# A change to a kernel

A Trainium2 kernel in raw Bass. Each change is traced through the code before it is run; then its result is given, and at the end why.

## The inputs

The reference program's inputs, by name, type and shape:

~~~text
x: float32 [8, 256, 512]
ctx_2048: float32 [8, 256, 512]
mask_BxS2_ff1: float32 [8, 256]
L0_xattn_Wq: float32 [512, 512]
L0_xattn_bq: float32 [512]
L0_xattn_Wk: float32 [512, 512]
L0_xattn_bk: float32 [512]
L0_xattn_Wv: float32 [512, 512]
L0_xattn_bv: float32 [512]
L0_xattn_Wqf: float32 [64, 32]
L0_xattn_Wkf: float32 [64, 32]
L0_xattn_Wo: float32 [512, 512]
L0_xattn_bo: float32 [512]
L0_ffn_w_gate: float32 [2048, 512]
L0_ffn_w_up: float32 [2048, 512]
L0_ffn_w_down: float32 [512, 2048]
L0_ffn_subln_weight: float32 [2048]
~~~

## The kernel

This version passes the check below.

~~~python
from contextlib import ExitStack
import numpy as np
import concourse.bass as bass
from concourse import mybir
from concourse.alu_op_type import AluOpType as ALU
ACT = mybir.ActivationFunctionType
F32 = mybir.dt.float32
F32R = mybir.dt.float32r
BF16 = mybir.dt.bfloat16
AX_X = mybir.AxisListType.X
RADD = bass.bass_isa.ReduceOp.add
P = 128
NB = 8
T = 256
H = 512
KC = H // P
NP = 8
FI = 2048
HF = FI // 2
VW = 66
VP = 68
NT = NB * T // P
MAGIC = 12582912.0
class Plan:
    def __init__(self):
        self.steps = []
        self.index = {}
    def add(self, lane, name, cost, waits, fn, dma=None):
        waits = [w for w in waits if w]
        for w in waits:
            assert w in self.index, (name, w)
        assert name not in self.index, name
        self.index[name] = len(self.steps)
        self.steps.append((lane, name, cost, waits, fn, dma))
        return name
    def queues(self):
        n = len(self.steps)
        users = [[] for _ in range(n)]
        missing = [0] * n
        due = [0.0] * n
        lanes = {}
        for i, (lane, _, _, waits, _, _) in enumerate(self.steps):
            lanes.setdefault(lane, []).append(i)
            ws = {self.index[w] for w in waits}
            missing[i] = len(ws)
            for w in ws:
                users[w].append(i)
        need = [1e9] * n
        t = 0.0
        for i in lanes["pe"]:
            need[i] = t
            t += self.steps[i][2]
        for i in reversed(range(n)):
            _, _, cost, _, _, dma = self.steps[i]
            for u in users[i]:
                need[i] = min(need[i], need[u] - cost - (0.1 if dma is None else 2.0))
        open_ = {lane: [i for i in q if not missing[i]] for lane, q in lanes.items()}
        head = 0
        free = {lane: 1.9 if lane == "act" else 0.0 for lane in lanes}
        out = {lane: [] for lane in lanes}
        moved = 0.0
        for _ in range(n):
            best = None
            for lane, q in open_.items():
                if lane == "pe":
                    if head < len(lanes["pe"]) and not missing[lanes["pe"][head]]:
                        i = lanes["pe"][head]
                    else:
                        continue
                elif q:
                    i = min(q, key=lambda j: (max(due[j], free[lane] + 0.2), need[j], j))
                else:
                    continue
                t = max(due[i], free[lane])
                if best is None or (t, i) < best[:2]:
                    best = (t, i, lane)
            t, i, lane = best
            if lane == "pe":
                head += 1
            else:
                open_[lane].remove(i)
            _, name, cost, _, _, dma = self.steps[i]
            out[lane].append(i)
            if dma is None:
                free[lane] = t + cost
                end = t + cost + 0.1
            else:
                free[lane] = t + 0.1
                moved = max(moved, t + 1.3) + cost
                end = moved + 1.2
            for u in users[i]:
                missing[u] -= 1
                due[u] = max(due[u], end)
                if not missing[u] and self.steps[u][0] != "pe":
                    open_[self.steps[u][0]].append(u)
        return out
    def emit(self, nc, block, sems, dma_sems):
        order = self.queues()
        wanted = {w for s in self.steps for w in s[3]}
        at = {}
        for lane, q in order.items():
            count = 0
            for i in q:
                _, name, _, _, _, dma = self.steps[i]
                if dma is None:
                    if name in wanted:
                        count += 1
                        at[name] = (sems[lane], count)
        issued = {}
        for lane, q in order.items():
            for i in q:
                _, name, _, _, _, dma = self.steps[i]
                if dma is not None:
                    issued[dma] = issued.get(dma, 0) + 16
                    at[name] = (dma_sems[dma], issued[dma])
        def run(lane, eng):
            seen = {}
            for i in order.get(lane, []):
                _, name, _, waits, fn, dma = self.steps[i]
                need = {}
                for w in waits:
                    s, v = at[w]
                    if need.get(s, (0, None))[0] < v:
                        need[s] = (v, w)
                for s, (v, _) in need.items():
                    if seen.get(s, 0) < v:
                        eng.wait_ge(s, v)
                        seen[s] = v
                last = fn(eng)
                if dma is not None:
                    last.then_inc(dma_sems[dma], 16)
                elif name in at:
                    last.then_inc(sems[lane], 1)
        block.tensor(lambda e: run("pe", e))
        block.scalar(lambda e: run("act", e))
        block.vector(lambda e: run("dve", e))
        block.gpsimd(lambda e: run("pool", e))
        def sync(e):
            run("sp", e)
            e.wait_ge(dma_sems["out"], issued["out"])
        block.sync(sync)
def xattn_bitffn_kernel(nc, x_d, ctx_d, wk_d, wv_d, wq_d, wo_d, feat_d, small_d, bv_d, bo_d, g_d, wg_d, wu_d, wd_d, out_d):
    pl = Plan()
    add = pl.add
    dma_names = ["xqT0", "xqT1", "xqT2", "yqT0", "yqT1", "yqT2", "yqT3"]
    with ExitStack() as es:
        def sb(name, shape, dt):
            return es.enter_context(nc.sbuf_tensor(name, shape, dt))
        ps = es.enter_context(nc.psum_tensor("ps", [P, 8, 512], F32))
        wqh = sb("wqh", [P, KC, H], F32R)
        wql = sb("wql", [P, KC, H], F32R)
        woh = sb("woh", [P, KC, H], F32R)
        wol = sb("wol", [P, KC, H], F32R)
        fth = sb("fth", [P, 512], F32R)
        ftl = sb("ftl", [P, 512], F32R)
        tern = [sb(n, [P, 4 * FI], BF16) for n in ("tg", "tu", "td")]
        kvc = sb("kvc", [P, NB, NP, 33], F32)
        g_b = sb("g_b", [P, FI], F32)
        bo_b = sb("bo_b", [P, H], F32)
        small = sb("small", [P, 152], F32)
        eye, bq, bk, mask = small[:, 0:128], small[:, 128:132], small[:, 132:136], small[:, 136:152]
        xs = sb("xs", [P, NT, H], F32)
        qoh = sb("qoh", [P, 1024], F32R)
        qol = sb("qol", [P, 1024], F32R)
        xn = sb("xn", [P, 2, H], F32)
        cm = sb("cm", [P, 2], F32)
        wsum = sb("wsum", [P, 12], F32)
        wst = sb("wst", [P, 16], F32)
        st = sb("st", [P, 2, NT, 6], F32)
        mv = sb("mv", [P, 2, NT, 2], F32)
        lnv = sb("lnv", [P, 2, NT], F32)
        rstd = sb("rstd", [P, 2, NT], F32)
        tk = sb("tk", [P, 18, NT], F32)
        dn = sb("dn", [P, 2, 16], F32)
        rd = sb("rd", [P, 2, 16], F32)
        AM, SXI, SX, SX3, CC, C2, S0, S1, SS, VE, RS, CRS, M0, M1, MX, SYI, SO, KK = range(18)
        sy = sb("sy", [P, NT], F32)
        top = es.enter_context(ExitStack())
        aph = top.enter_context(nc.sbuf_tensor("aph", [P, 2048], F32R))
        apl = top.enter_context(nc.sbuf_tensor("apl", [P, 2048], F32R))
        with ExitStack() as early:
            def sbk(name, shape, dt):
                return early.enter_context(nc.sbuf_tensor(name, shape, dt))
            craw = sbk("craw", [P, 2, KC * T], F32)
            wkh = sbk("wkh", [P, KC, H], F32R)
            wkl = sbk("wkl", [P, KC, H], F32R)
            kp = sbk("kp", [P, 2, 1024], F32)
            vt = sbk("vt", [P, 4, NP, VP], F32)
            bv_b = bo_b
            fraw = kp[:, 0, 0:512]
        def sbt(name, shape, dt):
            return top.enter_context(nc.sbuf_tensor(name, shape, dt))
        kvh = sbt("kvh", [P, NP, VW], F32R)
        kvl = sbt("kvl", [P, NP, VW], F32R)
        rb = sbt("rb", [P, HF], F32)
        zb = sbt("zb", [P, 4, HF], F32)
        yqb = sbt("yqb", [P, FI], BF16)
        yqT2 = sbt("yqT", [P, 2, 16, P], BF16)
        xq32 = sbt("xq32", [P, H], F32)
        xqb = sbt("xqb", [P, H], BF16)
        xqT = sbt("xqT", [P, 3, KC, P], BF16)
        top.close()
        yqTe = sb("yqTe", [P, 2, 16, P], BF16)
        rbe = sb("rbe", [P, HF], F32)
        LATE = NT - 2
        def yqT(i):
            return yqTe[:, i - LATE, :, :] if i >= LATE else yqT2[:, i % 2, :, :]
        def f32(ap):
            return ap.bitcast(F32)
        def dma(name, mb, waits, out, in_, sem):
            if sem not in dma_names:
                dma_names.append(sem)
            return add("sp", name, 2.9 * mb, waits, lambda e: e.dma_start(out, in_), sem)
        def mm(name, cost, waits, out, lhsT, rhs, start, stop):
            return add("pe", name, cost, waits, lambda e: e.matmul(out, lhsT, rhs, start=start, stop=stop))
        def act(name, cost, waits, out, in_, func, **kw):
            return add("act", name, cost, waits, lambda e: e.activation(out, in_, func, **kw))
        def tt(lane, name, cost, waits, out, a, b, op):
            return add(lane, name, cost, waits, lambda e: e.tensor_tensor(out, a, b, op))
        def ts(lane, name, cost, waits, out, a, s1, s2, op0, op1):
            return add(lane, name, cost, waits, lambda e: e.tensor_scalar(out, a, s1, s2, op0, op1))
        def stt(name, cost, waits, out, a, s, b, op0, op1):
            return add("dve", name, cost, waits, lambda e: e.scalar_tensor_tensor(out, a, s, b, op0, op1))
        def recip(name, cost, waits, out, a):
            return add("dve", name, cost, waits, lambda e: e.reciprocal(out, a))
        def products(tag, cost, waits, out, left, right, first=True, last=True):
            (lh, ll), (rh, rl) = left, right
            mm(tag + ".0", cost, waits, out, lh, rh, first, False)
            mm(tag + ".1", cost, [], out, lh, rl, False, False)
            return mm(tag + ".2", cost, [], out, ll, rh, False, last)
        add("pool", "cm0", 0.05, [], lambda e: e.memset(cm[:, 0:1], MAGIC))
        add("pool", "cm1", 0.05, [], lambda e: e.memset(cm[:, 1:2], -0.5))
        add("pool", "ones", 0.2, [], lambda e: e.memset(vt[:, :, :, 32:34], 1.0))
        slot = [xs[:, 4 * s:4 * s + 4, :].rearrange("p a b -> p (a b)") for s in range(4)]
        slot_user = [[], [], [], []]
        def load_slot(name, s, src):
            return dma(name, 1.0, slot_user[s], slot[s], src, f"slot{s}")
        def split(tag, s, n, hi, lo, loads, war=()):
            w = FI // n
            slot_user[s] = []
            for h in range(n):
                c = slice(w * h, w * h + w)
                waits = [loads[h % len(loads)], *war]
                hh = act(f"{tag}.hi{h}", 0.06 + w * 8.7e-4, waits, hi[:, c], slot[s][:, c], ACT.Copy)
                slot_user[s].append(tt("dve", f"{tag}.lo{h}", 0.07 + w * 1.04e-3, [hh] + waits, lo[:, c], slot[s][:, c], f32(hi[:, c]), ALU.subtract))
            return slot_user[s]
        def flat(t):
            return t[:, :, :].rearrange("p a b -> p (a b)")
        bank_user = {b: [] for b in range(8)}
        listed = []
        turn = [0]
        end1 = "at1.7.2"
        def ctx_load(b, n=1):
            w = KC * T // n
            for h in range(n):
                c = slice(w * h, w * h + w)
                dma(f"ctx{b}.in{h}", 0.5 / n, ctx_lo[b - 2] if b > 1 else [], craw[:, b % 2, c], ctx_d[b][:, c], f"ctx{b % 2}.{h}")
        def ctx_split(b, n=1):
            war = [f"v{b - 2}.1.3.2"] if b > 1 else []
            w = KC * T // n
            ctx_lo[b] = []
            for h in range(n):
                o = slice(w * h, w * h + w)
                c = slice(1024 * (b % 2) + w * h, 1024 * (b % 2) + w * h + w)
                act(f"ctx{b}.hi{h}", 0.06 + w * 8.7e-4, [f"ctx{b}.in{h}"] + war, aph[:, c], craw[:, b % 2, o], ACT.Copy)
                ctx_lo[b].append(tt("dve", f"ctx{b}.lo{h}", 0.07 + w * 1.04e-3, [f"ctx{b}.in{h}", f"ctx{b}.hi{h}"] + war, apl[:, c], craw[:, b % 2, o], f32(aph[:, c]), ALU.subtract))
        ctx_lo = {}
        cw = [slice(H * c, H * c + H) for c in range(KC)]
        def load_piece(c):
            dma(f"Wk.in{c}", 0.25, [], slot[0][:, cw[c]], wk_d[:, cw[c]], f"Wk{c}")
        def load_values(c):
            dma(f"Wv.in{c}", 0.25, [], slot[1][:, cw[c]], wv_d[:, cw[c]], f"Wv{c}")
        ctx_load(0, 2)
        for c in range(KC):
            load_piece(c)
        dma("small", 0.1, [], small[:, :], small_d, "small")
        dma("feat", 0.25, [], fraw, feat_d, "feat")
        for c in range(KC):
            load_values(c)
        dma("bv", 0.25, [], bv_b[:, :], bv_d, "bv")
        ctx_load(1)
        load_slot("Wq", 2, wq_d)
        ctx_split(0, 2)
        Wk_lo = split("Wk", 0, KC, flat(wkh), flat(wkl), [f"Wk.in{c}" for c in range(KC)])
        act("feat.hi", 0.52, ["feat"], fth[:, :], fraw, ACT.Copy)
        tt("dve", "feat.lo", 0.6, ["feat.hi"], ftl[:, :], fraw, f32(fth[:, :]), ALU.subtract)
        Wv_lo = split("Wv", 1, KC, flat(woh), flat(wol), [f"Wv.in{c}" for c in range(KC)])
        Wq_lo = split("Wq", 2, 2, flat(wqh), flat(wql), ["Wq"])
        dma("g", 1.0, [], g_b[:, :], g_d, "g")
        raw_d = [wg_d, wu_d, wd_d]
        chunk_slot = [3, 0, 1, 2]
        def ternary_load(w):
            for c in range(4):
                s = chunk_slot[c]
                ld = load_slot(f"w{w}.{c}", s, raw_d[w][:, c * 2048:c * 2048 + 2048])
                act(f"w{w}.{c}.abs", 1.85, [ld], tern[w][:, c * 2048:c * 2048 + 2048], slot[s], ACT.Abs, accum_out=wsum[:, 4 * w + c:4 * w + c + 1])
        def ternary(w):
            q = 4 * w
            add("dve", f"w{w}.sum", 0.07, [f"w{w}.{c}.abs" for c in range(4)],
                lambda e: e.tensor_reduce(wst[:, q:q + 1], wsum[:, q:q + 4], AX_X, ALU.add))
            add("pool", f"w{w}.all", 0.4, [f"w{w}.sum"],
                lambda e: e.partition_all_reduce(wst[:, q + 1:q + 2], wst[:, q:q + 1], P, RADD))
            ts("pool", f"w{w}.mean", 0.25, [f"w{w}.all"], wst[:, q + 2:q + 3], wst[:, q + 1:q + 2], 1.0 / (FI * H), 1e-5, ALU.mult, ALU.max)
            recip(f"w{w}.scale", 0.07, [f"w{w}.mean"], wst[:, q + 3:q + 4], wst[:, q + 2:q + 3])
            for c in range(4):
                s = chunk_slot[c]
                t = tern[w][:, c * 2048:c * 2048 + 2048]
                act(f"w{w}.{c}.fma", 1.95, [f"w{w}.scale", f"w{w}.{c}.abs", "cm0"], slot[s], slot[s], ACT.Identity, scale=wst[:, q + 3:q + 4], bias=cm[:, 0:1])
                ts("dve", f"w{w}.{c}.min", 1.13, [f"w{w}.{c}.fma"], t, slot[s], MAGIC, 1.0, ALU.subtract, ALU.min)
                slot_user[s] = [f"w{w}.{c}.min"]
                add("dve", f"w{w}.{c}.tern", 0.6, [f"w{w}.{c}.min"], lambda e, t=t: e.tensor_scalar(t, t, -1.0, None, ALU.max))
        Mg, Mu, Md = wst[:, 2:3], wst[:, 6:7], wst[:, 10:11]
        CW = wst[:, 12:13]
        def biased(tag, oqs, outs, k, bias):
            for oq, src in zip(oqs, outs):
                act(f"{tag}.{oq}.hi", 0.4, [k, "small"], qoh[:, T * oq:T * oq + T], src, ACT.Identity, bias=bias[:, oq:oq + 1])
            los = []
            for oq, src in zip(oqs, outs):
                qs = slice(T * oq, T * oq + T)
                los.append(stt(f"{tag}.{oq}.lo", 0.4, [f"{tag}.{oqs[-1]}.hi", f"{tag}.{oq}.hi", k, "small"], qol[:, qs], src, bias[:, oq:oq + 1], f32(qoh[:, qs]), ALU.add, ALU.subtract))
            return los
        def keys(b):
            c0 = 1024 * (b % 2)
            first = b == 0
            banks = (0, 1, 2, 3) if first else (2, 2, 3, 3) if b % 2 else (0, 0, 1, 1)
            order = [(oq, kc) for kc in range(KC) for oq in range(4)] if first else [(oq, kc) for oq in range(4) for kc in range(KC)]
            outs = [ps[:, banks[oq], 256 * (0 if first else oq % 2):256 * (0 if first else oq % 2) + 256] for oq in range(4)]
            for oq, kc in order:
                waits = [ctx_lo[b][kc * len(ctx_lo[b]) // KC], Wk_lo[kc]]
                if kc == 0 and (first or oq % 2 == 0):
                    waits += bank_user[banks[oq]]
                ws = slice(P * oq, P * oq + P)
                cs = slice(c0 + T * kc, c0 + T * kc + T)
                k = products(f"kT{b}.{oq}.{kc}", 0.2 if first and kc < 2 else 0.1077, waits, outs[oq], (wkh[:, kc, ws], wkl[:, kc, ws]), (aph[:, cs], apl[:, cs]), kc == 0, kc == KC - 1)
                if kc == KC - 1 and (first or oq % 2):
                    oqs = (oq,) if first else (oq - 1, oq)
                    bank_user[banks[oq]] = biased(f"kT{b}", oqs, [outs[z] for z in oqs], k, bk)
        def values(b, t):
            c0 = 1024 * (b % 2)
            out = ps[:, 4 + t, :]
            calls = []
            for kc in range(KC):
                cs = slice(c0 + T * kc + P * t, c0 + T * kc + P * t + P)
                for z in range(3):
                    def call(kc=kc, cs=cs, z=z):
                        waits = [Wv_lo[kc]] + ctx_lo[b] + (bank_user[4 + t] if kc == z == 0 else [])
                        left, right = apl if z == 2 else aph, wol if z == 1 else woh
                        last = kc == KC - 1 and z == 2
                        k = mm(f"v{b}.{t}.{kc}.{z}", 0.2138, waits, out, left[:, cs], right[:, kc, :], kc == z == 0, last)
                        if last:
                            dst = vt[:, (2 * b + t) % 4, :, :].rearrange("p a (c d) -> p a c d", c=2)[:, :, :, 0:32]
                            src = out.rearrange("p (a c d) -> p a c d", a=NP, c=2)
                            bvv = bv_b[:, :].rearrange("p (a c d) -> p a c d", a=NP, c=2)
                            bank_user[4 + t] = [tt("dve", f"v{b}.{t}.rows", 0.62, [k, "bv", "ones"], dst, src, bvv, ALU.add)]
                    calls.append(call)
            return calls
        def features(b):
            for t in range(2):
                for hf in range(2):
                    bank = (2 - 2 * t if b % 2 == 0 else 2 * t) + hf
                    for q in (2 * hf, 2 * hf + 1):
                        out = ps[:, bank, 256 * (q % 2):256 * (q % 2) + 256]
                        i = 2 * b + t
                        waits = [f"kT{b}.{q}.lo", "feat.lo"] + (bank_user[bank] if q % 2 == 0 else [])
                        qs = slice(T * q + P * t, T * q + P * t + P)
                        k = products(f"kf{i}.{q}", 0.1077, waits, out, (qoh[:, qs], qol[:, qs]), (fth[:, 0:256], ftl[:, 0:256]))
                    bank_user[bank] = [ts("dve", f"kf{i}.{hf}.rows", 0.66, [k, "small"], kp[:, t, 512 * hf:512 * hf + 512], ps[:, bank, :], 0.0, mask[:, i:i + 1], ALU.max, ALU.mult)]
        def kv(b):
            calls = []
            for half in range(2):
                for pr in range(4 * half, 4 * half + 4):
                    for t in range(2):
                        def call(half=half, pr=pr, t=t):
                            i = 2 * b + t
                            waits = [f"kf{i}.{half}.rows", f"v{b}.{t}.rows"] + (bank_user[6 + half] if pr % 4 == t == 0 else [])
                            out = ps[:, 6 + half, VW * (pr % 4):VW * (pr % 4) + VW]
                            k = mm(f"kv{b}.{pr}.{t}", 0.214, waits, out, kp[:, t, P * pr:P * pr + P], vt[:, i % 4, pr, 0:VW], t == 0, t == 1)
                            if pr % 4 == 3 and t == 1:
                                src = ps[:, 6 + half, 0:4 * VW].rearrange("p (c d) -> p c d", c=4)
                                for nm, r, c in (("even", 0, 0), ("odd", 64, 33)):
                                    act(f"kv{b}.{half}.{nm}", 0.3, [k], kvc[r:r + 64, b, 4 * half:4 * half + 4, :], src[r:r + 64, :, c:c + 33], ACT.Copy)
                                bank_user[6 + half] = [f"kv{b}.{half}.even", f"kv{b}.{half}.odd"]
                        calls.append(call)
            return calls
        Mg, Mu, Md = wst[:, 2:3], wst[:, 6:7], wst[:, 10:11]
        CW = wst[:, 12:13]
        def biased(tag, oqs, outs, k, bias):
            for oq, src in zip(oqs, outs):
                act(f"{tag}.{oq}.hi", 0.4, [k, "small"], qoh[:, T * oq:T * oq + T], src, ACT.Identity, bias=bias[:, oq:oq + 1])
            los = []
            for oq, src in zip(oqs, outs):
                qs = slice(T * oq, T * oq + T)
                los.append(stt(f"{tag}.{oq}.lo", 0.4, [f"{tag}.{oqs[-1]}.hi", f"{tag}.{oq}.hi", k, "small"], qol[:, qs], src, bias[:, oq:oq + 1], f32(qoh[:, qs]), ALU.add, ALU.subtract))
            return los
        def bank():
            if listed:
                return listed.pop(0)
            turn[0] += 1
            return 4 + (turn[0] - 1) % 4
        def ln_stats(w, i, ready):
            add("dve", f"ln{w}.{i}.bst", 0.61, ready, lambda e: e.bn_stats(st[:, w, i, :], xs[:, i, :]))
            add("dve", f"ln{w}.{i}.agg", 0.08, [f"ln{w}.{i}.bst"], lambda e: e.bn_aggr(mv[:, w, i, :], st[:, w, i, :]))
            ts("pool", f"ln{w}.{i}.var", 0.25, [f"ln{w}.{i}.agg"], lnv[:, w, i:i + 1], mv[:, w, i, 1:2], 1.0, 1e-5, ALU.mult, ALU.add)
            return tt("pool", f"ln{w}.{i}.rstd", 0.47, [f"ln{w}.{i}.var", "cm1"], rstd[:, w, i:i + 1], lnv[:, w, i:i + 1], cm[:, 1:2], ALU.pow)
        def ln1(a):
            for t in range(2):
                i = 2 * a + t
                r = ln_stats(0, i, [f"x{a}"])
                war = [f"oT{i - 2}.3"] if a else []
                ts("dve", f"xn{i}", 0.34, [r, f"ln0.{i}.agg"] + war, xn[:, t, :], xs[:, i, :], mv[:, 0, i, 0:1], rstd[:, 0, i:i + 1], ALU.subtract, ALU.mult)
        def transposes(tag, t, waits):
            b = bank()
            for kc in range(KC):
                out, src = ps[:, b, P * kc:P * kc + P], xn[:, t, P * kc:P * kc + P]
                add("pe", f"{tag}.{kc}", 0.11, (waits + bank_user[b] + ["small"]) if kc == 0 else [], lambda e, out=out, src=src: e.transpose(out, src, eye))
            return b, f"{tag}.3"
        def s1(a, t):
            i = 2 * a + t
            b, k = transposes(f"xT{i}", t, [f"xn{i}"])
            src = ps[:, b, :].rearrange("p (a c) -> p a c", a=KC)
            def cols(z):
                return z[:, 0:1024].rearrange("p (a c) -> p a c", a=KC)[:, :, P * t:P * t + P]
            act(f"xT{i}.hi", 0.5, [k], cols(aph), src, ACT.Copy)
            bank_user[b] = [tt("dve", f"xT{i}.lo", 0.62, [k, f"xT{i}.hi"], cols(apl), src, f32(cols(aph)), ALU.subtract)]
        def s2(a):
            for o2 in range(2):
                b = bank()
                for oq in (2 * o2, 2 * o2 + 1):
                    out = ps[:, b, 256 * (oq % 2):256 * (oq % 2) + 256]
                    ws = slice(P * oq, P * oq + P)
                    for kc in range(KC):
                        waits = []
                        if kc == 0:
                            waits = Wq_lo + [f"xT{2 * a}.lo", f"xT{2 * a + 1}.lo"] + (bank_user[b] if oq % 2 == 0 else [])
                        cs = slice(T * kc, T * kc + T)
                        k = products(f"qT{a}.{oq}.{kc}", 0.1077, waits, out, (wqh[:, kc, ws], wql[:, kc, ws]), (aph[:, cs], apl[:, cs]), kc == 0, kc == KC - 1)
                bank_user[b] = biased(f"qT{a}", (2 * o2, 2 * o2 + 1), [ps[:, b, 0:256], ps[:, b, 256:512]], k, bq)
        def features_of(a):
            return (flat(wkh), flat(wkl)) if a == 0 else (aph[:, :], apl[:, :])
        def s3(a, quads=range(4)):
            fh, fl = features_of(a)
            for q in quads:
                b = bank()
                for hf in range(2):
                    out = ps[:, b, 256 * hf:256 * hf + 256]
                    fs = slice(256 + P * hf, 256 + P * hf + P)
                    qs = slice(T * q, T * q + T)
                    waits = [f"qT{a}.{q}.lo"] + (bank_user[b] if hf == 0 else [])
                    k = products(f"qf{a}.{q}.{hf}", 0.1077, waits, out, (fth[:, fs], ftl[:, fs]), (qoh[:, qs], qol[:, qs]))
                cs = slice(512 * q, 512 * q + 512)
                act(f"qf{a}.{q}.hi", 0.5, [k], fh[:, cs], ps[:, b, :], ACT.Relu)
                bank_user[b] = [stt(f"qf{a}.{q}.lo", 0.62, [k, f"qf{a}.{q}.hi"], fl[:, cs], ps[:, b, :], 0.0, f32(fh[:, cs]), ALU.max, ALU.subtract)]
        def kv_blocks(a):
            war = [f"at{2 * a - 1}.7.2"] if a else []
            for nm, r, c in (("even", 0, 0), ("odd", 64, 33)):
                src = kvc[r:r + 64, a, :, :]
                hi, lo = kvh[r:r + 64, :, c:c + 33], kvl[r:r + 64, :, c:c + 33]
                act(f"kvh{a}.{nm}", 0.4, [f"kv{a}.0.{nm}", f"kv{a}.1.{nm}", "kvh0"] + war, hi, src, ACT.Copy)
                tt("dve", f"kvl{a}.{nm}", 0.35, [f"kvh{a}.{nm}", "kvl0"] + war, lo, src, f32(hi), ALU.subtract)
        def s4(a, t, cost=0.032):
            i = 2 * a + t
            calls = []
            for half in range(2):
                def first(half=half):
                    return bank()
                cell = {}
                for p4 in range(4):
                    pr = 4 * half + p4
                    cs = slice(T * pr + P * t, T * pr + P * t + P)
                    for z in range(3):
                        def call(half=half, pr=pr, p4=p4, z=z, cs=cs, cell=cell):
                            waits = []
                            if p4 == 0 and z == 0:
                                cell["b"] = bank()
                                waits = bank_user[cell["b"]] + [f"kvl{a}.even", f"kvl{a}.odd"]
                            if z == 0 and pr % 2 == 0:
                                waits = waits + [f"qf{a}.{pr // 2}.lo"]
                            b = cell["b"]
                            out = ps[:, b, VP * p4:VP * p4 + VW]
                            left = features_of(a)[z == 2]
                            right = kvl if z == 1 else kvh
                            mm(f"at{i}.{pr}.{z}", cost, waits, out, left[:, cs], right[:, pr, :], z == 0, z == 2)
                            if p4 == 3 and z == 2:
                                rows(half, b, f"at{i}.{pr}.{z}")
                        calls.append(call)
            def rows(half, b, k):
                src = ps[:, b, 0:4 * VP].rearrange("p (c d) -> p c d", c=4)
                d = slice(8 * half, 8 * half + 8)
                den = dn[:, t, d].rearrange("p (c d) -> p c d", c=4)
                add("dve", f"dn{i}.{half}", 0.08, [k], lambda e: e.tensor_scalar(den, src[:, :, 32:34], 1e-8, None, ALU.add))
                recip(f"rd{i}.{half}", 0.12, [f"dn{i}.{half}"], rd[:, t, d], dn[:, t, d])
                dst = xn[:, t, 256 * half:256 * half + 256].rearrange("p (c d e) -> p c d e", c=4, d=2)
                num = src.rearrange("p c (d e) -> p c d e", d=2)[:, :, :, 0:32]
                sc = rd[:, t, d].rearrange("p (c d) -> p c d", c=4).unsqueeze(3).broadcast_to((P, 4, 2, 32))
                bank_user[b] = [tt("dve", f"on{i}.{half}", 0.35, [k, f"rd{i}.{half}"], dst, num, sc, ALU.mult)]
            return calls
        def s5(a, t):
            i = 2 * a + t
            tt("pool", f"xbo{i}", 1.23, [f"xn{i}", "bo"], xs[:, i, :], xs[:, i, :], bo_b[:, :], ALU.add)
            b, k = transposes(f"oT{i}", t, [f"on{i}.0", f"on{i}.1"])
            cs = slice(512 * t, 512 * t + 512)
            act(f"oT{i}.hi", 0.5, [k], qoh[:, cs], ps[:, b, :], ACT.Copy)
            bank_user[b] = [tt("dve", f"oT{i}.lo", 0.62, [k, f"oT{i}.hi"], qol[:, cs], ps[:, b, :], f32(qoh[:, cs]), ALU.subtract)]
        def col(k, i):
            return tk[:, k, i:i + 1]
        def s6(a, t):
            i = 2 * a + t
            b = bank()
            for kc in range(KC):
                cs = slice(512 * t + P * kc, 512 * t + P * kc + P)
                waits = [f"oT{i}.lo"] + Wo_lo + bank_user[b] if kc == 0 else []
                k = products(f"pr{i}.{kc}", 0.2138, waits, ps[:, b, :], (qoh[:, cs], qol[:, cs]), (woh[:, kc, :], wol[:, kc, :]), kc == 0, kc == KC - 1)
            bank_user[b] = [tt("dve", f"x1.{i}", 0.62, [k, f"xbo{i}"], xs[:, i, :], ps[:, b, :], xs[:, i, :], ALU.add)]
            r = ln_stats(1, i, [f"x1.{i}"])
            war = [f"xq{i - 1}.b"] if i else [end1]
            ts("dve", f"xm{i}", 0.34, [r, f"ln1.{i}.agg"] + war, xq32[:, :], xs[:, i, :], mv[:, 1, i, 0:1], rstd[:, 1, i:i + 1], ALU.subtract, ALU.mult)
            add("dve", f"am{i}", 0.61, [f"xm{i}"], lambda e: e.tensor_reduce(col(AM, i), xq32[:, :], AX_X, ALU.max, apply_absolute_value=True))
            ts("pool", f"sxi{i}", 0.3, [f"am{i}"], col(SXI, i), col(AM, i), 1e-5, 1.0 / 127.0, ALU.max, ALU.mult)
            recip(f"sx{i}", 0.07, [f"sxi{i}"], col(SX, i), col(SXI, i))
            act(f"xq{i}.m", 0.7, [f"sx{i}", f"am{i}", f"xm{i}", "cm0"], xq32[:, :], xq32[:, :], ACT.Identity, scale=col(SX, i), bias=cm[:, 0:1])
            war = [f"xqT{i - 1}"] if i else [end1]
            add("dve", f"xq{i}.b", 0.34, [f"xq{i}.m"] + war, lambda e: e.tensor_scalar(xqb[:, :], xq32[:, :], MAGIC, None, ALU.subtract))
            war = [f"U{i - 3}.1"] if i > 2 else [end1]
            add("sp", f"xqT{i}", 0.4, [f"xq{i}.b"] + war, lambda e: e.dma_start_transpose(xqT[:, i % 3, :, :], xqb[:, :]), f"xqT{i % 3}")
            ts("pool", f"sx3{i}", 0.35, [f"sxi{i}"], col(SX3, i), col(SXI, i), col(SXI, i), col(SXI, i), ALU.mult, ALU.mult)
            tt("pool", f"cc{i}", 0.15, [f"sx3{i}", "CW"], col(CC, i), col(SX3, i), CW, ALU.mult)
            ts("pool", f"c2{i}", 0.25, [f"cc{i}"], col(C2, i), col(CC, i), col(CC, i), 1.0 / FI, ALU.mult, ALU.mult)
        def gate_up(i, h):
            calls = []
            base = 4 * h if i >= NT - 3 else 0
            for w, nm, b0 in ((0, "G", base), (1, "U", base + 2)):
                for kc in range(KC):
                    for n in range(2):
                        def call(w=w, nm=nm, b0=b0, kc=kc, n=n):
                            waits = []
                            if kc == 0 and n == 0:
                                waits = bank_user[b0] + bank_user[b0 + 1] + [f"xqT{i}"] + [f"w{w}.{c}.tern" for c in range(4)]
                            o = FI * kc + HF * h + 512 * n
                            last = kc == KC - 1 and n == 1
                            name = f"{nm}{i}.{h}" if last else f"{nm}{i}.{h}.{kc}.{n}"
                            mm(name, 0.2138, waits, ps[:, b0 + n, :], xqT[:, i % 3, kc, :], tern[w][:, o:o + 512], kc == 0, kc == KC - 1)
                            if last:
                                gate_rows() if nm == "G" else up_rows()
                        calls.append(call)
            u = 2 * i + h
            zs = zb[:, u % 4, :]
            two = u >= 2 * NT - 6
            r_ = rbe if two and u % 2 else rb
            r_war = f"at{NT - 1}.7.2" if u == 2 * NT - 5 else f"zz{u - 1 - two}" if u else end1
            def gate_rows():
                act(f"R{u}", 0.95, [f"G{i}.{h}"] + [r_war], r_[:, :], ps[:, base:base + 2, :].rearrange("p a b -> p (a b)"), ACT.Relu)
                bank_user[base] = bank_user[base + 1] = [f"R{u}"]
                act(f"RR{u}", 0.97, [f"R{u}"], r_[:, :], r_[:, :], ACT.Square)
            def up_rows():
                war = [f"yb{u - 4}"] if u > 3 else [end1]
                bank_user[base + 2] = bank_user[base + 3] = [tt("dve", f"Z{u}", 1.15, [f"U{i}.{h}", f"RR{u}"] + war, zs, ps[:, base + 2:base + 4, :].rearrange("p a b -> p (a b)"), r_[:, :], ALU.mult)]
                quick = u == 2 * NT - 1
                act(f"zz{u}", 1.07, [f"Z{u}"], r_[:, :], zs, ACT.Square, accum_out=col(S0 + h, i))
                tt("dve" if quick else "pool", f"Y{u}", 1.15 if quick else 2.3, [f"Z{u}", f"zz{u}", "g"], zs, zs, g_b[:, HF * h:HF * h + HF], ALU.mult)
                add("dve", f"ym{u}", 1.15, [f"Y{u}"], lambda e: e.tensor_reduce(col(M0 + h, i), zs, AX_X, ALU.max, apply_absolute_value=True))
                if h:
                    quantize()
            def quantize():
                tt("pool", f"ss{i}", 0.15, [f"zz{u - 1}", f"zz{u}"], col(SS, i), col(S0, i), col(S1, i), ALU.add)
                ts("pool", f"ve{i}", 0.25, [f"ss{i}", f"c2{i}"], col(VE, i), col(SS, i), col(C2, i), 1e-6, ALU.mult, ALU.add)
                tt("pool", f"rs{i}", 0.47, [f"ve{i}", "cm1"], col(RS, i), col(VE, i), cm[:, 1:2], ALU.pow)
                tt("pool", f"crs{i}", 0.15, [f"rs{i}", f"cc{i}"], col(CRS, i), col(RS, i), col(CC, i), ALU.mult)
                ts("pool", f"mx{i}", 0.35, [f"ym{u - 1}", f"ym{u}", f"crs{i}"], col(MX, i), col(M0, i), col(M1, i), col(CRS, i), ALU.max, ALU.mult)
                ts("pool", f"syi{i}", 0.3, [f"mx{i}"], col(SYI, i), col(MX, i), 1e-5, 1.0 / 127.0, ALU.max, ALU.mult)
                recip(f"sy{i}", 0.07, [f"syi{i}"], sy[:, i:i + 1], col(SYI, i))
                tt("dve" if i >= NT - 3 else "pool", f"kk{i}", 0.1, [f"sy{i}", f"crs{i}"], col(KK, i), sy[:, i:i + 1], col(CRS, i), ALU.mult)
                tt("pool", f"so{i}", 0.15, [f"syi{i}", "w2.mean"], col(SO, i), col(SYI, i), Md, ALU.mult)
                for hh in range(2):
                    v = 2 * i + hh
                    z = zb[:, v % 4, :]
                    ready = [f"kk{i}", f"ym{v}", f"Y{v}", "cm0"]
                    if v == 2 * NT - 1:
                        ts("dve", f"yk{v}", 0.72, ready, z, z, col(KK, i), cm[:, 0:1], ALU.mult, ALU.add)
                    else:
                        act(f"yk{v}", 1.13, ready, z, z, ACT.Identity, scale=col(KK, i), bias=cm[:, 0:1])
                    war = [f"yqT{i - 1}"] if i else [end1]
                    dst = yqb[:, HF * hh:HF * hh + HF]
                    add("dve", f"yb{v}", 0.6, [f"yk{v}"] + war, lambda e, dst=dst, z=z: e.tensor_scalar(dst, z, MAGIC, None, ALU.subtract))
                war = [f"at{NT - 1}.7.2"] if i >= LATE else [f"D{i - 2}.15"] if i > 1 else [end1]
                if i == NT - 1:
                    for hh in range(2):
                        add("sp", f"yqT{i}.{hh}", 0.9, [f"yb{2 * i + hh}"] + war,
                            lambda e, hh=hh: e.dma_start_transpose(yqT(i)[:, 8 * hh:8 * hh + 8, :], yqb[:, HF * hh:HF * hh + HF]), f"yqT{3 - hh}")
                else:
                    add("sp", f"yqT{i}", 1.8, [f"yb{2 * i}", f"yb{2 * i + 1}"] + war, lambda e: e.dma_start_transpose(yqT(i), yqb[:, :]), f"yqT{i % 4}")
            return calls
        def down(i):
            calls = []
            cell = {}
            for j in range(16):
                def call(j=j):
                    waits = []
                    if j == 0:
                        cell["b"] = bank()
                        waits = [f"yqT{i}.0" if i == NT - 1 else f"yqT{i}"] + [f"w2.{c}.tern" for c in range(4)] + bank_user[cell["b"]]
                    if j == 8 and i == NT - 1:
                        waits = [f"yqT{i}.1"]
                    b = cell["b"]
                    k = mm(f"D{i}.{j}", 0.2138, waits, ps[:, b, :], yqT(i)[:, j, :], tern[2][:, 512 * j:512 * j + 512], j == 0, j == 15)
                    if j == 15:
                        bank_user[b] = [stt(f"y{i}", 0.7, [k, f"so{i}", f"ln1.{i}.bst", f"xm{i}"], xs[:, i, :], ps[:, b, :], col(SO, i), xs[:, i, :], ALU.mult, ALU.add)]
                        dma(f"out{i}", 0.25, [f"y{i}"], out_d[i // 2, :, i % 2, :], xs[:, i, :], "out")
                calls.append(call)
            return calls
        def mix(main, side, lag=0, end=0):
            side = list(side)
            left, room = len(side), len(main) - lag - end
            for n, call in enumerate(main):
                call()
                k = n - lag + 1
                while side and k > 0 and left - len(side) < (left * k + room - 1) // room:
                    side.pop(0)()
            for call in side:
                call()
        ternary_load(0)
        last = NB - 1
        for b in range(NB):
            keys(b)
            if b == last:
                break
            if b:
                mix(kv(b - 1), [])
            if b >= 1:
                ctx_load(b + 1)
            else:
                ctx_split(1)
            mix(values(b, 0) + values(b, 1), [])
            if b >= 1:
                ctx_split(b + 1)
            features(b)
            if b in (0, 2, 4):
                ternary(b // 2)
                if b < 4:
                    ternary_load(b // 2 + 1)
            if b == 4:
                ts("pool", "CW", 0.3, ["w0.mean", "w1.mean"], CW, Mg, Mg, Mu, ALU.mult, ALU.mult)
                load_slot("Wo", 3, wo_d)
                for n in range(6):
                    dma(f"x{n}", 0.5, slot_user[n // 2], xs[:, 2 * n:2 * n + 2, :], x_d[n], f"x{n}")
            if b == 5:
                ln1(0)
        add("pool", "kvh0", 0.5, ctx_lo[last], lambda e: e.memset(f32(kvh[:, :, :]), 0.0))
        add("pool", "kvl0", 0.5, ctx_lo[last], lambda e: e.memset(f32(kvl[:, :, :]), 0.0))
        listed += [4, 5, 0, 1]
        mix(kv(last - 1), [])
        s1(0, 0)
        s1(0, 1)
        kv_blocks(0)
        features(last)
        s2(0)
        listed += [2, 3, 0, 1]
        s3(0, (0, 1))
        main = values(last, 0) + values(last, 1)
        mix(main[:6], [])
        s3(0, (2, 3))
        listed += [2, 3, 0, 1]
        mix(main[6:], s4(0, 0, 0.1) + s4(0, 1, 0.1), 4)
        left = kv(last)
        mix(left[:8], [])
        dma("bo", 0.25, [f"v{last}.0.rows", f"v{last}.1.rows"], bo_b[:, :], bo_d, "bo")
        Wo_lo = split("Wo", 3, 2, flat(woh), flat(wol), ["Wo"], [f"v{last}.1.3.2"])
        for n in range(6, NB):
            dma(f"x{n}", 0.5, slot_user[n // 2], xs[:, 2 * n:2 * n + 2, :], x_d[n], f"x{n}")
        listed += [4, 5, 6, 7, 4, 5, 6, 7]
        s5(0, 0)
        s5(0, 1)
        mix(left[8:], [])
        ln1(1)
        s6(0, 0)
        s1(1, 0)
        s1(1, 1)
        s6(0, 1)
        s2(1)
        kv_blocks(1)
        for p in range(NB - 1):
            a, n = p + 1, p + 2
            ahead = n < NB
            early = (0, 1) if p == 0 or not ahead else ()
            s3(a, early)
            mix(gate_up(2 * p, 0), [])
            s3(a, [q for q in range(4) if q not in early])
            if p:
                kv_blocks(a)
            side = s4(a, 0) + s4(a, 1)
            side.insert(36, lambda: s5(a, 0))
            if ahead:
                main = gate_up(2 * p, 1) + (down(2 * p - 1) if p else []) + gate_up(2 * p + 1, 0) + gate_up(2 * p + 1, 1)
            else:
                main = down(2 * p - 2) + gate_up(2 * p, 1) + down(2 * p - 1)
            mix(main, side, 6, 10)
            s5(a, 1)
            if ahead:
                ln1(n)
            s6(a, 0)
            if ahead:
                s1(n, 0)
                s1(n, 1)
            s6(a, 1)
            if ahead:
                s2(n)
            if n < NB - 1:
                mix(down(2 * p), [])
        for i in range(NT - 3, NT):
            mix(gate_up(i, 0), [])
            mix(gate_up(i, 1), [])
        for i in range(NT - 4, NT):
            mix(down(i), [])
        sems = {lane: es.enter_context(nc.semaphore(f"s_{lane}")) for lane in ("pe", "act", "dve", "pool", "sp")}
        dma_sems = {n: es.enter_context(nc.semaphore(f"q_{n}")) for n in dma_names}
        with nc.Block() as block:
            pl.emit(nc, block, sems, dma_sems)
_INS = ["x", "ctx", "wk", "wv", "wq", "wo", "feat", "small", "bv", "bo", "g", "wg", "wu", "wd"]
def kernel(**inputs):
    import numpy as _np
    import concourse.bacc as _bacc
    from concourse import mybir as _mybir
    from concourse.bass_utils import run_bass_kernel_spmd as _run
    a = {k: _np.asarray(v) for k, v in inputs.items()}
    def rows(w, k):
        return w.T.reshape(k, P, -1).transpose(1, 0, 2).reshape(P, -1)
    def wide(v):
        return _np.broadcast_to(v, (P, v.size))
    def cols(v):
        return v.reshape(-1, P).T
    feat = _np.zeros((P, 512), _np.float32)
    for j, w in enumerate((a["L0_xattn_Wkf"], a["L0_xattn_Wqf"])):
        for h in range(4):
            feat[32 * h:32 * h + 32, 256 * j + 64 * h:256 * j + 64 * h + 64] = w.T
    small = _np.concatenate([_np.eye(P, dtype=_np.float32), cols(a["L0_xattn_bq"]), cols(a["L0_xattn_bk"]), cols(a["mask_BxS2_ff1"].reshape(-1))], 1)
    laid = {
        "x": a["x"].reshape(NB, 2, P, H).transpose(0, 2, 1, 3),
        "ctx": a["ctx_2048"].reshape(NB, T, KC, P).transpose(0, 3, 2, 1).reshape(NB, P, KC * T),
        "wk": rows(a["L0_xattn_Wk"], KC), "wv": rows(a["L0_xattn_Wv"], KC),
        "wq": rows(a["L0_xattn_Wq"], KC), "wo": rows(a["L0_xattn_Wo"], KC),
        "feat": feat, "small": small,
        "bv": wide(a["L0_xattn_bv"]), "bo": wide(a["L0_xattn_bo"]), "g": wide(a["L0_ffn_subln_weight"]),
        "wg": rows(a["L0_ffn_w_gate"], KC), "wu": rows(a["L0_ffn_w_up"], KC), "wd": rows(a["L0_ffn_w_down"], 16),
    }
    nc = _bacc.Bacc("TRN2", target_bir_lowering=False, num_devices=1)
    arrays, args = {}, []
    for name in _INS:
        v = _np.ascontiguousarray(laid[name])
        arrays[f"in_{name}_dram"] = v
        args.append(nc.dram_tensor(f"in_{name}_dram", v.shape, _mybir.dt.from_np(v.dtype), kind="ExternalInput").ap())
    args.append(nc.dram_tensor("out_0_dram", (NB, P, 2, H), _mybir.dt.float32, kind="ExternalOutput").ap())
    xattn_bitffn_kernel(nc, *args)
    r = _run(nc, [arrays], core_ids=[0])
    return r.results[0]["out_0_dram"].reshape(NB, P, 2, H).transpose(0, 2, 1, 3).reshape(NB, T, H)
~~~

## The check

Each version is built for the chip and then run in the instruction-level simulator with its race detector on. The run must end, and the outputs must be finite and agree with the reference within bounds. A version can fail by a data race, a semaphore race, a deadlock, NaN or inf, wrong values, a read of memory that it has not written, or a refusal by the build. The simulator fills memory that was never written with NaN and refuses most reads of bytes that still belong to an earlier tile.

## Change 1, to the kernel above

~~~diff
--- before.py
+++ after.py
@@ -151,7 +151,7 @@
         wql = sb("wql", [P, KC, H], F32R)
         woh = sb("woh", [P, KC, H], F32R)
         wol = sb("wol", [P, KC, H], F32R)
-        fth = sb("fth", [P, 512], F32R)
+        fth = sb("fth", [P, 384], F32R)
         ftl = sb("ftl", [P, 512], F32R)
         tern = [sb(n, [P, 4 * FI], BF16) for n in ("tg", "tu", "td")]
         kvc = sb("kvc", [P, NB, NP, 33], F32)
@@ -186,14 +186,16 @@
             wkl = sbk("wkl", [P, KC, H], F32R)
             kp = sbk("kp", [P, 2, 1024], F32)
             vt = sbk("vt", [P, 4, NP, VP], F32)
+            fpd = sbk("fpd", [P, 256], F32R)
             bv_b = bo_b
-            fraw = kp[:, 0, 0:512]
+            fraw = kp[:, 0, 0:640]
         def sbt(name, shape, dt):
             return top.enter_context(nc.sbuf_tensor(name, shape, dt))
         kvh = sbt("kvh", [P, NP, VW], F32R)
         kvl = sbt("kvl", [P, NP, VW], F32R)
+        qy = sbt("qy", [P, 1024], F32R)
         rb = sbt("rb", [P, HF], F32)
-        zb = sbt("zb", [P, 4, HF], F32)
+        zb = sbt("zb", [P, 3, HF], F32)
         yqb = sbt("yqb", [P, FI], BF16)
         yqT2 = sbt("yqT", [P, 2, 16, P], BF16)
         xq32 = sbt("xq32", [P, H], F32)
@@ -202,7 +204,15 @@
         top.close()
         yqTe = sb("yqTe", [P, 2, 16, P], BF16)
         rbe = sb("rbe", [P, HF], F32)
+        zbe = sb("zbe", [P, HF], F32)
         LATE = NT - 2
+        zuser = {}
+        for u in range(2 * NT):
+            zuser[u] = u % 3 if u < 2 * NT - 6 else {26: 2, 27: 3, 28: 0, 29: 1, 30: 2, 31: 3}[u]
+        def zbuf(u):
+            z = zuser[u]
+            before = [w for w in range(u) if zuser[w] == z]
+            return zbe[:, :] if z == 3 else zb[:, z, :], before[-1] if before else None
         def yqT(i):
             return yqTe[:, i - LATE, :, :] if i >= LATE else yqT2[:, i % 2, :, :]
         def f32(ap):
@@ -282,8 +292,10 @@
         load_slot("Wq", 2, wq_d)
         ctx_split(0, 2)
         Wk_lo = split("Wk", 0, KC, flat(wkh), flat(wkl), [f"Wk.in{c}" for c in range(KC)])
-        act("feat.hi", 0.52, ["feat"], fth[:, :], fraw, ACT.Copy)
-        tt("dve", "feat.lo", 0.6, ["feat.hi"], ftl[:, :], fraw, f32(fth[:, :]), ALU.subtract)
+        act("feat.hi", 0.52, ["feat"], fth[:, :], fraw[:, 0:384], ACT.Copy)
+        act("fpad.hi", 0.4, ["feat"], fpd[:, :], fraw[:, 384:640], ACT.Copy)
+        tt("dve", "fpad.lo", 0.4, ["fpad.hi"], ftl[:, 256:512], fraw[:, 384:640], f32(fpd[:, :]), ALU.subtract)
+        tt("dve", "feat.lo", 0.4, ["feat.hi"], ftl[:, 0:256], fraw[:, 0:256], f32(fth[:, 0:256]), ALU.subtract)
         Wv_lo = split("Wv", 1, KC, flat(woh), flat(wol), [f"Wv.in{c}" for c in range(KC)])
         Wq_lo = split("Wq", 2, 2, flat(wqh), flat(wql), ["Wq"])
         dma("g", 1.0, [], g_b[:, :], g_d, "g")
@@ -311,13 +323,16 @@
                 add("dve", f"w{w}.{c}.tern", 0.6, [f"w{w}.{c}.min"], lambda e, t=t: e.tensor_scalar(t, t, -1.0, None, ALU.max))
         Mg, Mu, Md = wst[:, 2:3], wst[:, 6:7], wst[:, 10:11]
         CW = wst[:, 12:13]
-        def biased(tag, oqs, outs, k, bias):
+        def biased(tag, oqs, outs, k, bias, copy=None):
             for oq, src in zip(oqs, outs):
                 act(f"{tag}.{oq}.hi", 0.4, [k, "small"], qoh[:, T * oq:T * oq + T], src, ACT.Identity, bias=bias[:, oq:oq + 1])
+                if copy is not None:
+                    act(f"{tag}.{oq}.copy", 0.4, [k, "small"], copy[:, T * oq:T * oq + T], src, ACT.Identity, bias=bias[:, oq:oq + 1])
             los = []
+            copies = [f"{tag}.{oq}.copy" for oq in oqs] if copy is not None else []
             for oq, src in zip(oqs, outs):
                 qs = slice(T * oq, T * oq + T)
-                los.append(stt(f"{tag}.{oq}.lo", 0.4, [f"{tag}.{oqs[-1]}.hi", f"{tag}.{oq}.hi", k, "small"], qol[:, qs], src, bias[:, oq:oq + 1], f32(qoh[:, qs]), ALU.add, ALU.subtract))
+                los.append(stt(f"{tag}.{oq}.lo", 0.4, [f"{tag}.{oqs[-1]}.hi", f"{tag}.{oq}.hi", k, "small"] + copies, qol[:, qs], src, bias[:, oq:oq + 1], f32(qoh[:, qs]), ALU.add, ALU.subtract))
             return los
         def keys(b):
             c0 = 1024 * (b % 2)
@@ -384,13 +399,16 @@
             return calls
         Mg, Mu, Md = wst[:, 2:3], wst[:, 6:7], wst[:, 10:11]
         CW = wst[:, 12:13]
-        def biased(tag, oqs, outs, k, bias):
+        def biased(tag, oqs, outs, k, bias, copy=None):
             for oq, src in zip(oqs, outs):
                 act(f"{tag}.{oq}.hi", 0.4, [k, "small"], qoh[:, T * oq:T * oq + T], src, ACT.Identity, bias=bias[:, oq:oq + 1])
+                if copy is not None:
+                    act(f"{tag}.{oq}.copy", 0.4, [k, "small"], copy[:, T * oq:T * oq + T], src, ACT.Identity, bias=bias[:, oq:oq + 1])
             los = []
+            copies = [f"{tag}.{oq}.copy" for oq in oqs] if copy is not None else []
             for oq, src in zip(oqs, outs):
                 qs = slice(T * oq, T * oq + T)
-                los.append(stt(f"{tag}.{oq}.lo", 0.4, [f"{tag}.{oqs[-1]}.hi", f"{tag}.{oq}.hi", k, "small"], qol[:, qs], src, bias[:, oq:oq + 1], f32(qoh[:, qs]), ALU.add, ALU.subtract))
+                los.append(stt(f"{tag}.{oq}.lo", 0.4, [f"{tag}.{oqs[-1]}.hi", f"{tag}.{oq}.hi", k, "small"] + copies, qol[:, qs], src, bias[:, oq:oq + 1], f32(qoh[:, qs]), ALU.add, ALU.subtract))
             return los
         def bank():
             if listed:
@@ -434,7 +452,11 @@
                             waits = Wq_lo + [f"xT{2 * a}.lo", f"xT{2 * a + 1}.lo"] + (bank_user[b] if oq % 2 == 0 else [])
                         cs = slice(T * kc, T * kc + T)
                         k = products(f"qT{a}.{oq}.{kc}", 0.1077, waits, out, (wqh[:, kc, ws], wql[:, kc, ws]), (aph[:, cs], apl[:, cs]), kc == 0, kc == KC - 1)
-                bank_user[b] = biased(f"qT{a}", (2 * o2, 2 * o2 + 1), [ps[:, b, 0:256], ps[:, b, 256:512]], k, bq)
+                bank_user[b] = biased(f"qT{a}", (2 * o2, 2 * o2 + 1), [ps[:, b, 0:256], ps[:, b, 256:512]], k, bq, qy if a else None)
+                if a:
+                    qs = slice(512 * o2, 512 * o2 + 512)
+                    dma(f"qx{a}.{o2}", 0.125, bank_user[b], f32(qoh[64:128, qs]), f32(qol[0:64, qs]), f"qx{o2}")
+                    dma(f"qy{a}.{o2}", 0.125, bank_user[b], f32(qy[0:64, qs]), f32(qol[64:128, qs]), f"qy{o2}")
         def features_of(a):
             return (flat(wkh), flat(wkl)) if a == 0 else (aph[:, :], apl[:, :])
         def s3(a, quads=range(4)):
@@ -443,10 +465,15 @@
                 b = bank()
                 for hf in range(2):
                     out = ps[:, b, 256 * hf:256 * hf + 256]
-                    fs = slice(256 + P * hf, 256 + P * hf + P)
+                    one = slice(P * hf, P * hf + P)
                     qs = slice(T * q, T * q + T)
-                    waits = [f"qT{a}.{q}.lo"] + (bank_user[b] if hf == 0 else [])
-                    k = products(f"qf{a}.{q}.{hf}", 0.1077, waits, out, (fth[:, fs], ftl[:, fs]), (qoh[:, qs], qol[:, qs]))
+                    war = bank_user[b] if hf == 0 else []
+                    if a == 0:
+                        k = products(f"qf{a}.{q}.{hf}", 0.1077, [f"qT{a}.{q}.lo"] + war, out, (fpd[:, one], ftl[:, 256 + P * hf:384 + P * hf]), (qoh[:, qs], qol[:, qs]))
+                    else:
+                        both = qy if hf else qoh
+                        mm(f"qf{a}.{q}.{hf}.0", 0.1077, [f"qx{a}.{q // 2}", f"qy{a}.{q // 2}"] + war, out, fth[:, 256:384], both[:, qs], True, False)
+                        k = mm(f"qf{a}.{q}.{hf}.1", 0.1077, [], out, ftl[:, 256 + P * hf:384 + P * hf], both[:, qs], False, True)
                 cs = slice(512 * q, 512 * q + 512)
                 act(f"qf{a}.{q}.hi", 0.5, [k], fh[:, cs], ps[:, b, :], ACT.Relu)
                 bank_user[b] = [stt(f"qf{a}.{q}.lo", 0.62, [k, f"qf{a}.{q}.hi"], fl[:, cs], ps[:, b, :], 0.0, f32(fh[:, cs]), ALU.max, ALU.subtract)]
@@ -543,7 +570,7 @@
                                 gate_rows() if nm == "G" else up_rows()
                         calls.append(call)
             u = 2 * i + h
-            zs = zb[:, u % 4, :]
+            zs, z_before = zbuf(u)
             two = u >= 2 * NT - 6
             r_ = rbe if two and u % 2 else rb
             r_war = f"at{NT - 1}.7.2" if u == 2 * NT - 5 else f"zz{u - 1 - two}" if u else end1
@@ -552,7 +579,7 @@
                 bank_user[base] = bank_user[base + 1] = [f"R{u}"]
                 act(f"RR{u}", 0.97, [f"R{u}"], r_[:, :], r_[:, :], ACT.Square)
             def up_rows():
-                war = [f"yb{u - 4}"] if u > 3 else [end1]
+                war = [f"yb{z_before}"] if z_before is not None else [end1, f"at{NT - 1}.7.2"] if u == 27 else [end1]
                 bank_user[base + 2] = bank_user[base + 3] = [tt("dve", f"Z{u}", 1.15, [f"U{i}.{h}", f"RR{u}"] + war, zs, ps[:, base + 2:base + 4, :].rearrange("p a b -> p (a b)"), r_[:, :], ALU.mult)]
                 quick = u == 2 * NT - 1
                 act(f"zz{u}", 1.07, [f"Z{u}"], r_[:, :], zs, ACT.Square, accum_out=col(S0 + h, i))
@@ -572,7 +599,7 @@
                 tt("pool", f"so{i}", 0.15, [f"syi{i}", "w2.mean"], col(SO, i), col(SYI, i), Md, ALU.mult)
                 for hh in range(2):
                     v = 2 * i + hh
-                    z = zb[:, v % 4, :]
+                    z = zbuf(v)[0]
                     ready = [f"kk{i}", f"ym{v}", f"Y{v}", "cm0"]
                     if v == 2 * NT - 1:
                         ts("dve", f"yk{v}", 0.72, ready, z, z, col(KK, i), cm[:, 0:1], ALU.mult, ALU.add)
@@ -727,10 +754,11 @@
         return _np.broadcast_to(v, (P, v.size))
     def cols(v):
         return v.reshape(-1, P).T
-    feat = _np.zeros((P, 512), _np.float32)
-    for j, w in enumerate((a["L0_xattn_Wkf"], a["L0_xattn_Wqf"])):
-        for h in range(4):
-            feat[32 * h:32 * h + 32, 256 * j + 64 * h:256 * j + 64 * h + 64] = w.T
+    feat = _np.zeros((P, 640), _np.float32)
+    for h in range(4):
+        feat[32 * h:32 * h + 32, 64 * h:64 * h + 64] = a["L0_xattn_Wkf"].T
+        for c in (256, 384 + 128 * (h // 2)):
+            feat[32 * h:32 * h + 32, c + 64 * (h % 2):c + 64 * (h % 2) + 64] = a["L0_xattn_Wqf"].T
     small = _np.concatenate([_np.eye(P, dtype=_np.float32), cols(a["L0_xattn_bq"]), cols(a["L0_xattn_bk"]), cols(a["mask_BxS2_ff1"].reshape(-1))], 1)
     laid = {
         "x": a["x"].reshape(NB, 2, P, H).transpose(0, 2, 1, 3),
~~~

### Trace

1. Hunks in order.
- `fth` shrinks to 384 columns. `fpd` [P,256] F32R joins `early`. `fraw` becomes `kp[:, 0, 0:640]`.
- `qy` (4096 B) joins `top`, `zb` drops to 3 slots, and `zbe` is added after `rbe`. `zuser`/`zbuf` map u to a slot.
- The feature split becomes `feat.hi`, `fpad.hi`, `fpad.lo`, `feat.lo`.
- `biased` gains `copy`, in both definitions.
- `s2` adds DMAs `qx`, `qy` for a ≥ 1. `s3` uses three products for a = 0 and two matmuls otherwise.
- `zs`, the Z war list and `z` in `quantize` use `zbuf`.
- The host `feat` is 640 wide.

2. Layout, in bytes from the start of `aph`. aph is 0–8192 and apl 8192–16384.
Early: craw 16384–24576, wkh –32768, wkl –40960, kp –49152, vt –57856, fpd –58880.
Late: kvh –18496, kvl –20608, qy –24704, rb –28800, zb –41088, yqb –45184, yqT –53376, xq32 –55424, xqb –56448, xqT –59520.
After `top.close()`: yqTe 0–8192, rbe –12288, zbe –16384. The peak is still 59520 and `fth` gave back 512 B, so space does not grow.

3. Does `qy` hit live bytes? It covers craw[1] and 128 B of wkh. Its first writer is `qT1.0.copy`, which waits on k of `qT1`. On PE that is behind `at1.7.1`, the last reader of wkh. The Trainium skill states that matmuls start and complete in program order. The craw[1] readers are finished because keys(7) waited on `ctx_lo[7]`. Ordered.

4. rb and zb now lie elsewhere over wkh and wkl. R0 carries `end1`, as do Z0, Z1 and Z2. zb slot 2 reaches 128 B into kp, read by kv7; Z2 waits `U1.0`, which PE runs after kv7. xqT slots 1 and 2 touch fpd, whose last matmul reader is s3(0), ahead of `end1`.

5. zbuf by hand. u=0,1,2 use slots 0,1,2 with no predecessor. u=3 uses slot 0 and waits `yb0`. u=25 uses slot 1 after yb22. u=26 uses slot 2 after yb23. u=27 is zbe with `at15.7.2`, the last reader of apl. u=28 uses 0 after yb24, 29 uses 1 after yb25, 30 uses 2 after yb26, 31 uses zbe after yb27. Is there a cycle? yb27 needs yqT12, which needs D10.15, placed before the tail gate_ups. Z3 needs yb0, which needs nothing of a later u than ym1. No cycle.

6. s2/s3 for a ≥ 1. `qx` writes qoh[64:128] after both `.lo` of the pair, which read qoh. `qy` reads qol[64:128] and writes qy[0:64] after the copies, since `copies` is in the waits of `.lo`. qoh then holds hi rows 0–63 over lo rows 0–63, and qy holds lo rows 64–127 over hi rows 64–127. `fth[:, 256:384]` repeats the two-head block in both halves, so the products sum as intended. s3 waits both DMAs at full counts, and each `qx{o2}` semaphore has one DMA in flight per a. Sound.

7. The feature split. The new ops are
`act("fpad.hi", 0.4, ["feat"], fpd[:, :], fraw[:, 384:640], ...)`
`tt("dve", "fpad.lo", 0.4, ["fpad.hi"], ftl[:, 256:512], fraw[:, 384:640], ...)`.
Who waits on `fpad.lo`? s3(0) waits `qT0.q.lo` and the bank users; features waits `feat.lo`. Nobody names `fpad.lo`, and only `fpad.lo` names `fpad.hi`. Yet fraw is kp[:,0,0:640], overwritten by `kf0.0.rows` (columns 0:512) and `kf0.1.rows` (512:1024). The old single `feat.lo` covered this through the kf matmuls.

8. Can queue order save it? In `queues()`, `need` starts at 1e9 and, off PE, falls only through users. `fpad.lo` keeps 1e9 and `fpad.hi` about the same. The key `(max(due, free+0.2), need, j)` therefore puts both behind any ready work. The emission order is computable.

9. DMA order by need: ctx0.in0, Wk0, Wk1, ctx0.in1/Wk2, Wk3, Wv0–3, then feat (about 8.67), small (9.2), ctx1 (9.36), bv. Ends: Wv3 9.75, feat 10.48, small 10.77, ctx1 12.2, bv 12.9.
ACT: feat.hi 10.48–11.0. The four kT0 hi ops, due 10.77, beat fpad.hi and run to 12.6. ctx1.hi runs to 13.55, then fpad.hi 13.55–13.95.

10. DVE: feat.lo to 11.5, four kT0 lo to about 13.1, v0.0.rows to 13.7, ctx1.lo (due 13.65) to 14.86. fpad.lo has been due since 14.05, but v0.1.rows (due about 14.4) has finite need and wins, to 15.5.
PE: Wv3.lo is done at 11.06, values(0) ends about 14.3, and kf0's first two quarters end about 14.9. So kf0.0.rows is due 15.02, ready at 15.5, and again beats need 1e9. kf0.1.rows follows, due about 15.7. By this count fpad.lo is queued after kf0.0.rows.

11. Consequence. kf0.0.rows on DVE waits PE's k, which rests on kT0 lo/hi, feat.lo and the bank users. The ACT ops behind those waits precede fpad.hi in ACT's queue. With fpad.lo later on DVE, DVE has no wait covering fpad.hi before it writes kp[:,0,0:512]. ACT's read of kp[:,0,384:640] and DVE's write of 384:512 are unordered: a data race. In addition fpad.lo subtracts from overwritten key features, so ftl[:,256:512] is wrong for every query feature.

12. If the estimate were off and fpad.lo came first in DVE's queue, its wait on fpad.hi would order ACT's read before the DVE write, and qT0.lo on the same queue would follow it. The margin is about half a microsecond of modelled time, and the 1e9 need always pushes toward the late side.

13. Weighing. Layout, zbuf, qy and the two-matmul form hold. The fault is the unnamed `fpad.hi`/`fpad.lo` pair reading fraw inside kp. The unordered ACT read against the DVE write should be met early, at features(0), before any value is compared. Wrong values stand behind it. The forecast is a data race.

Verdict before the run: it fails with a data race (chance of passing: 13 in 100).

### Result

The version passed the check.

## Why change 1 passed

A near version failed with a data race:

~~~text
PsumBankConflict: PSUM bank conflict (core 0): PE WRITE(ps) and the earlier PE WRITE(ps) both use PSUM bank 2, partitions 0-31, and nothing orders them: the earlier instruction is PE instruction #915 and engine PE is only synchronized with PE instructions through #888. PSUM collision: two Tensor Engine matmuls from different row tiles (stationary operands at SBUF partitions 0 and 64, tiling mode 64x128) write the same PSUM bank quadrant (partitions 0-127 and 0-127) without ordering. The PE array runs different row tiles of one tiling mode concurrently; on trn2 this is NRT error 1004 (PSUM_COLLISION) at 4 or more fp32 columns per matmul and silently wrong sums at 1-2 columns.
[cut]
~~~

From that version to this one:

~~~diff
--- before.py
+++ after.py
@@ -153,5 +153,5 @@
         wol = sb("wol", [P, KC, H], F32R)
         fth = sb("fth", [P, 384], F32R)
-        ftl = sb("ftl", [P, 384], F32R)
+        ftl = sb("ftl", [P, 512], F32R)
         tern = [sb(n, [P, 4 * FI], BF16) for n in ("tg", "tu", "td")]
         kvc = sb("kvc", [P, NB, NP, 33], F32)
@@ -187,6 +187,7 @@
             kp = sbk("kp", [P, 2, 1024], F32)
             vt = sbk("vt", [P, 4, NP, VP], F32)
+            fpd = sbk("fpd", [P, 256], F32R)
             bv_b = bo_b
-            fraw = kp[:, 0, 0:384]
+            fraw = kp[:, 0, 0:640]
         def sbt(name, shape, dt):
             return top.enter_context(nc.sbuf_tensor(name, shape, dt))
@@ -292,6 +293,8 @@
         ctx_split(0, 2)
         Wk_lo = split("Wk", 0, KC, flat(wkh), flat(wkl), [f"Wk.in{c}" for c in range(KC)])
-        act("feat.hi", 0.52, ["feat"], fth[:, :], fraw, ACT.Copy)
-        tt("dve", "feat.lo", 0.6, ["feat.hi"], ftl[:, :], fraw, f32(fth[:, :]), ALU.subtract)
+        act("feat.hi", 0.52, ["feat"], fth[:, :], fraw[:, 0:384], ACT.Copy)
+        act("fpad.hi", 0.4, ["feat"], fpd[:, :], fraw[:, 384:640], ACT.Copy)
+        tt("dve", "fpad.lo", 0.4, ["fpad.hi"], ftl[:, 256:512], fraw[:, 384:640], f32(fpd[:, :]), ALU.subtract)
+        tt("dve", "feat.lo", 0.4, ["feat.hi"], ftl[:, 0:256], fraw[:, 0:256], f32(fth[:, 0:256]), ALU.subtract)
         Wv_lo = split("Wv", 1, KC, flat(woh), flat(wol), [f"Wv.in{c}" for c in range(KC)])
         Wq_lo = split("Wq", 2, 2, flat(wqh), flat(wql), ["Wq"])
@@ -463,14 +466,13 @@
                 for hf in range(2):
                     out = ps[:, b, 256 * hf:256 * hf + 256]
-                    r = slice(64 * hf, 64 * hf + 64)
-                    fs = slice(256, 256 + P)
+                    one = slice(P * hf, P * hf + P)
                     qs = slice(T * q, T * q + T)
                     war = bank_user[b] if hf == 0 else []
                     if a == 0:
-                        k = products(f"qf{a}.{q}.{hf}", 0.1077, [f"qT{a}.{q}.lo"] + war, out, (fth[r, fs], ftl[r, fs]), (qoh[r, qs], qol[r, qs]))
+                        k = products(f"qf{a}.{q}.{hf}", 0.1077, [f"qT{a}.{q}.lo"] + war, out, (fpd[:, one], ftl[:, 256 + P * hf:384 + P * hf]), (qoh[:, qs], qol[:, qs]))
                     else:
                         both = qy if hf else qoh
-                        mm(f"qf{a}.{q}.{hf}.0", 0.1077, [f"qx{a}.{q // 2}", f"qy{a}.{q // 2}"] + war, out, fth[:, fs], both[:, qs], True, False)
-                        k = mm(f"qf{a}.{q}.{hf}.1", 0.1077, [], out, ftl[r, fs], both[r, qs], False, True)
+                        mm(f"qf{a}.{q}.{hf}.0", 0.1077, [f"qx{a}.{q // 2}", f"qy{a}.{q // 2}"] + war, out, fth[:, 256:384], both[:, qs], True, False)
+                        k = mm(f"qf{a}.{q}.{hf}.1", 0.1077, [], out, ftl[:, 256 + P * hf:384 + P * hf], both[:, qs], False, True)
                 cs = slice(512 * q, 512 * q + 512)
                 act(f"qf{a}.{q}.hi", 0.5, [k], fh[:, cs], ps[:, b, :], ACT.Relu)
@@ -753,8 +755,9 @@
     def cols(v):
         return v.reshape(-1, P).T
-    feat = _np.zeros((P, 384), _np.float32)
+    feat = _np.zeros((P, 640), _np.float32)
     for h in range(4):
         feat[32 * h:32 * h + 32, 64 * h:64 * h + 64] = a["L0_xattn_Wkf"].T
-        feat[32 * h:32 * h + 32, 256 + 64 * (h % 2):320 + 64 * (h % 2)] = a["L0_xattn_Wqf"].T
+        for c in (256, 384 + 128 * (h // 2)):
+            feat[32 * h:32 * h + 32, c + 64 * (h % 2):c + 64 * (h % 2) + 64] = a["L0_xattn_Wqf"].T
     small = _np.concatenate([_np.eye(P, dtype=_np.float32), cols(a["L0_xattn_bq"]), cols(a["L0_xattn_bk"]), cols(a["mask_BxS2_ff1"].reshape(-1))], 1)
     laid = {
~~~

Most fragile was the query-feature matmul pair in `s3`. The near version sliced the operands with `r = slice(64 * hf, 64 * hf + 64)`. Its a = 0 products for hf 0 and 1 therefore contracted 64 rows starting at SBUF partitions 0 and 64, and both wrote halves of one bank. The message names exactly that: row tiles at 0 and 64, mode 64x128, bank 2. The pair is likely `qf0.0.0`/`qf0.0.1`, since `listed` gives `s3(0, (0, 1))` bank 2 first. For a ≥ 1 the second matmul had the same slice.

The deciding rule is in the message and in the PSUM page of the Trainium skill: different row tiles of one tiling mode may not write one bank and quadrant unordered, and queue order does not separate them. Disjoint columns do not help.

Here every operand spans 128 partitions: `(fpd[:, one], ftl[:, 256 + P * hf:384 + P * hf])` against `qoh[:, qs]`, and the same `ftl` slice against `both[:, qs]`. The host's zero rows in columns 384:640 select the two heads, so the sum is unchanged and no row tiles arise.

The unnamed `fpad` pair is safe by schedule only: by recount, both are queued before any `kT0` hi or lo.

On a chip. No chip run of this version is shown, and a pass in the simulator leaves that open.

The trace in hindsight. The forecast was wrong. Step 9 took the four kT0 hi ops as due at 10.77, when `small` lands, and never timed the kT0 matmuls. `Wk.lo0` ends near 5.2. `0.2 if first and kc < 2 else 0.1077` makes kT0 cost 24 × 0.2 + 24 × 0.1077 = 7.38, so the oq 0 result is ready near 11.8 and kT0 ends near 12.6.

ACT is free at about 11.0 and key `max(due[j], free[lane] + 0.2)` compares due time before `need`, so `fpad.hi` runs to 11.4 and `fpad.lo` follows `feat.lo` from 11.5 to 11.9. Step 8's claim that 1e9 puts them behind ready work is true, but no kT0 hi or lo is ready at those times. Step 10's end of values(0), 14.3, should be about 17.8, so `kf0.0.rows` is far later. Step 10's DVE order, step 11, the half-microsecond margin of step 12 and the forecast of step 13 fall with it. The first sentence of step 12 is the case that holds: `fpad.lo` comes first in DVE's queue, and its wait on `fpad.hi` orders ACT's read; its own read is covered by the kT0 lo increments queued after it, which PE waits for before the kf0 matmuls that `kf0.0.rows` waits for. This version has neither the race nor the wrong `ftl`.

Step 6 checked the sums and DMA waits but never the row tiles, where the near version broke.

To carry over. When matmuls that share a PSUM bank are cut to 64 contraction rows, check their start partitions for different row tiles. When an order rests on a cost-model queue, time the PE work that feeds the rival ops before judging it.
